# Second residual/output buffer for the per-chunk tail, and an earlier schedule for the head epilogue

A Trainium2 kernel in raw Bass, reviewed for correctness before it was run.

## The reference

~~~python
import numpy as np
import jax
import jax.numpy as jnp
def _softmax(x, axis=-1):
    return jax.nn.softmax(x, axis=axis)
def _gelu(x):
    return jax.nn.gelu(x, approximate=True)
def _silu(x):
    return jax.nn.silu(x)
def _sigmoid(x):
    return jax.nn.sigmoid(x)
def _layernorm(x, axis=-1, eps=1e-5):
    m = jnp.mean(x, axis=axis, keepdims=True)
    v = jnp.var(x, axis=axis, keepdims=True)
    return (x - m) / jnp.sqrt(v + eps)
def _scatter_add(tgt, idx, src, axis=0):
    return tgt.at[idx].add(src)
def _segment_sum(src, seg, n):
    return jax.ops.segment_sum(src, seg, n)
kernel_name = 'mk_adj_resnorm_d1_adj_256_2992c4'
def setup_inputs(seed: int = 0):
    np.random.seed(seed)
    _w = jnp.asarray
    def _rec_inputs():
        import jax
        import jax.numpy as jnp
        _gk = jax.random.key(seed)
        x = -0.000929 + 1 * jax.random.normal(jax.random.fold_in(_gk, 1), (8192, 256), jnp.float32)
        _a = jax.random.bernoulli(jax.random.fold_in(_gk, 2), 0.000976562, (8192, 8192))
        _a = jnp.logical_or(_a, jnp.swapaxes(_a, -1, -2))
        _a = jnp.logical_or(_a, jnp.eye(8192, dtype=bool))
        adj = _a.astype(jnp.int32)
        return x, adj
    x, adj = _rec_inputs()
    def _L0_gnn_setup():
        import jax, jax.numpy as jnp
        import numpy as np
        N = 4096
        IN_F = 256
        OUT_F = 64
        HEADS = 4
        NEG_SLOPE = 0.2
        key = jax.random.key(seed)
        k1, k2, k3, k4 = jax.random.split(key, 4)
        x = jax.random.normal(k1, (N, IN_F), dtype=jnp.float32)
        W = jax.random.normal(k2, (HEADS, IN_F, OUT_F), dtype=jnp.float32) * (1.0 / np.sqrt(IN_F))
        a = jax.random.normal(k3, (HEADS, 2 * OUT_F), dtype=jnp.float32) * (1.0 / np.sqrt(2 * OUT_F))
        adj_matrix = jax.random.randint(k4, (N, N), 0, 2, dtype=jnp.int32)
        return {'x': x, 'W': W, 'a': a, 'adj_matrix': adj_matrix}
    _L0_gnn_all = _L0_gnn_setup()
    _L0_gnn_in = {k: v for k, v in _L0_gnn_all.items() if k in ('W', 'a', )}
    del _L0_gnn_all
    return {
        "x": x,
        "adj": adj,
        "L0_gnn_W": _L0_gnn_in["W"],
        "L0_gnn_a": _L0_gnn_in["a"],
    }
def reference(x, adj, L0_gnn_W, L0_gnn_a):
    import jax
    import jax.numpy as jnp
    def _L0_gnn_ref(x, W, a, adj_matrix):
        import jax, jax.numpy as jnp
        import numpy as np
        N = 4096
        IN_F = 256
        OUT_F = 64
        HEADS = 4
        NEG_SLOPE = 0.2
        heads, in_f, out_f = W.shape
        n = x.shape[0]
        xt = jnp.einsum('ni,hio->hno', x, W)
        src = jnp.einsum('hnf,hf->hn', xt, a[:, :out_f])
        dst = jnp.einsum('hnf,hf->hn', xt, a[:, out_f:])
        e = jax.nn.leaky_relu(src[:, :, None] + dst[:, None, :], NEG_SLOPE)
        mask = (adj_matrix > 0)[None, :, :]
        e = jnp.where(mask, e, -jnp.inf)
        attention = jax.nn.softmax(e, axis=2)
        h_prime = jnp.einsum('hij,hjf->hif', attention, xt)
        return h_prime.transpose(1, 0, 2).reshape(n, heads * out_f)
    x = _layernorm(x + _L0_gnn_ref(x, L0_gnn_W, L0_gnn_a, adj), axis=-1)
    return x
_drawn_inputs = setup_inputs
def setup_inputs(seed=0):
    import zlib
    import numpy as np
    out = dict(_drawn_inputs(seed))
    spreads = {}
    factors = {}
    for name, (base, spread) in spreads.items():
        noise = np.random.default_rng([zlib.crc32(name.encode()), seed]).standard_normal(out[name].shape)
        drawn = base * np.exp(spread * noise) if base else spread * noise
        out[name] = jnp.asarray(drawn.astype(out[name].dtype))
    for name, factor in factors.items():
        out[name] = (out[name] * factor).astype(out[name].dtype)
    return out
~~~

## The kernel before

This version passed the check below.

~~~python
import concourse.bass as bass
from concourse import mybir
from contextlib import ExitStack
def gat_residual_norm(nc: bass.Bass, x: bass.AP, adj: bass.AP, W: bass.AP, a: bass.AP, out: bass.AP):
    fp32 = mybir.dt.float32
    fp16 = mybir.dt.float16
    fp8 = mybir.dt.float8e5
    fp8e4 = mybir.dt.float8e4
    u32 = mybir.dt.uint32
    i32 = mybir.dt.int32
    i8 = mybir.dt.int8
    u8 = mybir.dt.uint8
    ALU = mybir.AluOpType
    ACT = mybir.ActivationFunctionType
    AX = mybir.AxisListType
    PE = [mybir.EngineType.PE]
    RMAX = bass.bass_isa.ReduceOp.max
    P = 128
    N, F = x.shape
    H, _, O = W.shape
    B = 4
    T = 8
    CW = B * P
    RW = T * P
    NG = N // CW
    NC = N // RW
    NP = NC * H
    R = N // P
    KF = F // P
    VO = O + 1
    HV = 4 * VO
    SV = B * HV
    WX = F + 2 * H
    NB = 4
    UN = 2 * NG
    HALF = NG // 2
    SLOPE = 0.2
    EPS = 1e-5
    LOW = 2.0 ** 14
    EDGE = (0x40404040, 0x04040404)
    assert N % RW == 0 and F == KF * P and H == 4 and H * O == F and NG % NB == 0
    ctx = ExitStack()
    with ctx:
        def sb(name, shape, dt):
            return ctx.enter_context(nc.sbuf_tensor(name, shape, dt))
        def sem(name):
            return ctx.enter_context(nc.semaphore(name))
        AT = sb("AT", [P, NG, B, 2, P], u32)
        raw = sb("raw", [P, 4, B, CW], i32)
        nat = sb("nat", [P, 2, CW, B], u8)
        d_all = sb("d_all", [P, R, H], fp32)
        ab = sb("ab", [P, R, H, 2], fp32)
        ident = sb("ident", [P, P], fp32)
        mx = sb("mx", [P, H], fp32)
        M = sb("M", [P, H], fp32)
        rden = sb("rden", [P, T], fp32)
        stats = sb("stats", [P, T, 6], fp32)
        mv = sb("mv", [P, T, 2], fp32)
        rstd = sb("rstd", [P, T], fp32)
        half = sb("half", [P, T], fp32)
        shift = sb("shift", [P, T], fp32)
        big = sb("big", [P, 24144], fp32)
        def words(start, n):
            return big[:, start:start + n]
        Vr = words(0, 8320).bitcast(fp16)
        sgn = words(8320, 4096).bitcast(i8).rearrange("p (n b i) -> p n b i", n=NB, b=B)
        y = words(12416, 2048).rearrange("p (t f) -> p t f", t=T)
        u = words(14464, 1040).rearrange("p (q v) -> p q v", v=VO)
        neg = words(16384, 4096).bitcast(fp8).rearrange("p (n b i) -> p n b i", n=NB, b=B)
        srow = words(20544, 2048).rearrange("p (n i) -> p n i", n=2)
        xt = words(0, R * F).rearrange("p (r h o) -> p r h o", h=H, o=O)
        Vst = [words(16384 + n * 2080, 2080).bitcast(fp16).rearrange("p (h b v) -> p h b v", h=H, b=B) for n in range(2)]
        Wx = words(20544, KF * WX).rearrange("p (k n) -> p k n", k=KF)
        aB = words(21072, H * 2 * O).rearrange("p (h n) -> p h n", h=H)
        prod = words(21584, KF * F).rearrange("p (k h o) -> p k h o", k=KF, h=H)
        sT = words(22096, H * P)[0:R, :].rearrange("r (h p) -> r h p", h=H)
        s_all, dM, tM, tN, tP, e2 = [words(22608 + n * R * H, R * H).rearrange("p (r h) -> p r h", h=H) for n in range(6)]
        e1 = dM
        late = AT[:, HALF:NG].rearrange("p g b s i -> p (g b s i)").bitcast(fp32)
        xg = [late[:, n * B * F:(n + 1) * B * F].rearrange("p (b f) -> p b f", b=B) for n in range(2)]
        xT = [late[:, (2 + n) * B * F:(3 + n) * B * F].rearrange("p (k b q) -> p k b q", k=KF, b=B) for n in range(2)]
        UW = B * H * VO
        U1 = [late[:, n * UW:(n + 1) * UW].rearrange("p (h b v) -> p h b v", b=B, h=H) for n in range(2)]
        U2 = [late[:, (2 + n) * UW:(3 + n) * UW].rearrange("p (h b v) -> p h b v", b=B, h=H) for n in range(2)]
        acc = ctx.enter_context(nc.psum_tensor("acc", [P, 6, 512], fp32))
        tp = ctx.enter_context(nc.psum_tensor("tp", [P, 2, 512], fp32))
        s_dram = nc.dram_tensor("s_rows", [H, N], fp32, kind="Internal").ap()
        v_dram = nc.dram_tensor("v_parts", [H, NG, P, SV], fp16, kind="Internal").ap()
        w_in = sem("w_in")
        a_in = sem("a_in")
        x_in = [sem("x_in0"), sem("x_in1")]
        ident_set = sem("ident_set")
        prod_done = sem("prod_done")
        wx_done = sem("wx_done")
        xTp_done = sem("xTp_done")
        xT_done = sem("xT_done")
        xt_done = sem("xt_done")
        xt_kept = sem("xt_kept")
        mx_done = sem("mx_done")
        M_done = sem("M_done")
        exp_in = sem("exp_in")
        exp_done = sem("exp_done")
        nd_done = sem("nd_done")
        scaled = sem("scaled")
        sTp_done = sem("sTp_done")
        sT_done = sem("sT_done")
        s_out = sem("s_out")
        U1_done = sem("U1_done")
        U2_done = sem("U2_done")
        hi_done = sem("hi_done")
        lo_done = sem("lo_done")
        v_out = [sem("v_out0"), sem("v_out1")]
        v_in = [sem(f"v_in{g}") for g in range(NG)]
        raw_in = [sem(f"raw_in{k}") for k in range(4)]
        conv_done = sem("conv_done")
        tp_done = sem("tp_done")
        at_done = sem("at_done")
        row_in = [sem("row_in0"), sem("row_in1")]
        cmp_done = sem("cmp_done")
        sgn_done = sem("sgn_done")
        pos_done = sem("pos_done")
        neg_done = sem("neg_done")
        sums_done = sem("sums_done")
        part_done = sem("part_done")
        low_done = sem("low_done")
        u_done = sem("u_done")
        wu_done = sem("wu_done")
        join_done = sem("join_done")
        rden_done = sem("rden_done")
        tr_done = sem("tr_done")
        added = sem("added")
        res_in = sem("res_in")
        stats_done = sem("stats_done")
        mv_done = sem("mv_done")
        pow_done = sem("pow_done")
        shift_done = sem("shift_done")
        norm_done = sem("norm_done")
        out_done = sem("out_done")
        pe_passed = sem("pe_passed")
        pool_passed = sem("pool_passed")
        dve_passed = sem("dve_passed")
        block = ctx.enter_context(nc.Block())
        adj_v = adj.rearrange("(c p t) (g w) -> c g p t w", p=P, t=B, w=CW)
        x_v = x.rearrange("(g b p) f -> g p b f", p=P, b=B)
        res_v = x.rearrange("(c t p) f -> c p t f", p=P, t=T)
        out_v = out.rearrange("(c t p) f -> c p t f", p=P, t=T)
        s_v = s_dram.rearrange("h (c w) -> h c w", w=RW)
        sgnu = sgn.bitcast(u8)
        pos = sgn.bitcast(fp8)
        natw = [nat[:, n].rearrange("p w t -> p (w t)").bitcast(fp32) for n in range(2)]
        dflat = d_all[:, :, :].rearrange("p r h -> p (r h)")
        def word(t, n):
            return t[:, n].rearrange("p b i -> p (b i)").bitcast(u32)
        def edges(g):
            return AT[:, g].rearrange("p b s i -> p (b s i)")
        def xt_of(g):
            return xt[:, bass.ds(g * B, B)].rearrange("p b h o -> p h b o")
        def e_row(e, g):
            return e[:, bass.ds(g * B, B), :].rearrange("p b h -> p h b")
        def e_of(e, g):
            return e_row(e, g).unsqueeze(3).broadcast_to([P, H, B, O])
        def V_part(n, part):
            return Vst[n].rearrange("p h b v -> p (h b) v")[:, :, part * VO:(part + 1) * VO]
        def rows_of(U):
            return U.rearrange("p h b v -> p (h b) v")
        def slot(t, cd):
            q = t * 2 + cd
            return q // 3, (q % 3) * 2 * VO
        PIECES = ((0, 6), (6, 12), (12, 15), (15, 16))
        PART_OF_ROWS = (0, 0, 0, 1, 1, 1, 2, 2)
        def acc_piece(piece, part):
            q0, q1 = PIECES[piece]
            n = min(3, q1 - q0)
            v = acc[:, q0 // 3:(q1 + 2) // 3, 0:n * 2 * VO].rearrange("p k (s n) -> p k s n", s=n)
            return v[:, :, :, part * VO:(part + 1) * VO]
        def u_piece(piece):
            q0, q1 = PIECES[piece]
            n = min(3, q1 - q0)
            return u[:, q0:q1, :].rearrange("p (k s) v -> p k s v", s=n)
        def scalar_blocks(g):
            return B - g % 2
        def made_at(first, s):
            if not first:
                return [s // 2] if s % 2 == 0 else []
            if s < NG:
                return [k - UN for k in range(NG, UN) if (k - NG) * 2 // 3 == s]
            return [k for k in range(UN) if k * 3 // 2 == s - NG]
        def kept_at(first, after_first, s):
            if first:
                return [k for z in range(max(0, s - 2), s - 1) for k in made_at(True, z)]
            if s < 3:
                return [k - UN for z in range(s + 4 * NG - (2 if after_first else 3), s + 4 * NG - (1 if after_first else 2))
                        if z < 4 * NG for k in made_at(after_first, z)]
            return made_at(False, s - 3)
        @block.sync
        def _(sp):
            for k in range(KF):
                sp.dma_start(Wx[:, k, 0:F].rearrange("p (h o) -> p h o", h=H),
                             W[:, k * P:(k + 1) * P, :].rearrange("h p o -> p h o")).then_inc(w_in, 16)
            sp.dma_start(aB, a.rearrange("(q h) n -> q h n", q=1).broadcast_to([P, H, 2 * O])).then_inc(a_in, 16)
            def load(c, u):
                sp.wait_ge(conv_done, c * UN + u + 1)
                sp.dma_start(raw[:, u % 4], adj_v[2 * c + u % 2, u // 2]).then_inc(raw_in[u % 4], 16)
            with sp.Fori(0, NG // 4) as i:
                for n in range(4):
                    sp.wait_ge(xTp_done, 4 * i + n + 1)
                    sp.dma_start(xg[n % 2], x_v[4 * i + n]).then_inc(x_in[n % 2], 16)
                    sp.wait_ge(conv_done, 4 * i + n + 1)
                    sp.dma_start(raw[:, n], adj_v[n % 2, 2 * i + n // 2]).then_inc(raw_in[n], 16)
            for k in range(NG, NG + 4):
                load(0, k)
            def load_rows(c, h):
                sp.dma_start(srow[:, h % 2, :], s_v[h, c].partition_broadcast(P)).then_inc(row_in[h % 2], 16)
            def load_V(h, g):
                sp.dma_start(Vr[:, g * SV:(g + 1) * SV], v_dram[h, g]).then_inc(v_in[g], 16)
            sp.wait_ge(s_out, 16)
            load_rows(0, 0)
            with sp.Fori(0, HALF) as i:
                for n in range(2):
                    sp.wait_ge(lo_done, 2 * i + n + 3)
                    sp.dma_start(v_dram[:, 2 * i + n].rearrange("h p v -> p h v"),
                                 Vst[n].rearrange("p h b v -> p h (b v)")).then_inc(v_out[n], 16)
            sp.wait_ge(lo_done, NG + 2)
            sp.wait_ge(U2_done, 2 * NG)
            sp.wait_ge(hi_done, 2 * NG)
            for g in range(NG):
                sp.wait_ge(v_out[g % 2], 16 * (g // 2 + 2))
                load_V(0, g)
            def chunk(c, first=False, more=2):
                for h in range(H):
                    for g in range(NG):
                        s = h * NG + g
                        z = s - 2
                        if not (first and z < 0) and not (more == 0 and h == H - 1 and g >= 2):
                            sp.wait_ge(sums_done, 4 * NG * c + z + 5)
                            load_V((z // NG + 1) % H, z % NG)
                        if g == 3 and h < H - 1:
                            load_rows(c, h + 1)
                        if g == 3 and h == H - 1 and more:
                            load_rows(c + 1, 0)
                        for k in made_at(first, s):
                            ahead = (k + 4) // UN + 1
                            if ahead <= more:
                                load(c + ahead, (k + 4) % UN)
            chunk(0, first=True)
            with sp.Fori(1, NC - 2) as c:
                chunk(c)
            chunk(NC - 2, more=1)
            chunk(NC - 1, more=0)
        @block.gpsimd
        def _(pool):
            nc.gpsimd.memset(ident[:, :], 0.0).then_inc(ident_set, 1)
            pool.wait_ge(ident_set, 1)
            nc.gpsimd.affine_select(out=ident[:, :], in_=ident[:, :], compare_op=ALU.not_equal, fill=1.0,
                                    base=0, pattern=[[-1, P]], channel_multiplier=1).then_inc(ident_set, 1)
            nc.gpsimd.memset(half[:, :], -0.5).then_inc(ident_set, 1)
            pool.wait_ge(mx_done, 1)
            nc.gpsimd.partition_all_reduce(M[:, :], mx[:, :], P, RMAX).then_inc(M_done, 1)
            with pool.Fori(0, NG // 2) as i:
                for n in range(2):
                    g = 2 * i + n
                    pool.wait_ge(scaled, 2)
                    pool.wait_ge(lo_done, g + 1)
                    nc.gpsimd.tensor_tensor(out=U2[n][:, :, :, 0:O], in0=xt_of(g), in1=e_of(e2, g),
                                            op=ALU.mult).then_inc(U2_done, 1)
                    nc.gpsimd.tensor_copy(U2[n][:, :, :, O], e_row(e2, g)).then_inc(U2_done, 1)
            def load_res(c):
                pool.dma_start(y[:, :, :], res_v[c]).then_inc(res_in, 16)
            def deviation(c):
                pool.wait_ge(mv_done, c + 1)
                pool.sem_inc(pool_passed, 1)
                nc.gpsimd.tensor_scalar(rstd[:, :], mv[:, :, 1], EPS, None, ALU.add).then_inc(pow_done, 1)
                pool.wait_ge(pow_done, 2 * c + 1)
                nc.gpsimd.tensor_tensor(out=rstd[:, :], in0=rstd[:, :], in1=half[:, :], op=ALU.pow).then_inc(pow_done, 1)
                nc.gpsimd.tensor_scalar(shift[:, :], mv[:, :, 0], -1.0, None, ALU.mult).then_inc(shift_done, 1)
                pool.wait_ge(pow_done, 2 * c + 2)
                pool.wait_ge(shift_done, 2 * c + 1)
                nc.gpsimd.tensor_tensor(out=shift[:, :], in0=shift[:, :], in1=rstd[:, :], op=ALU.mult).then_inc(shift_done, 1)
            def store(c):
                pool.wait_ge(norm_done, T * c + T)
                pool.dma_start(out_v[c], y[:, :, :]).then_inc(out_done, 16)
            pool.wait_ge(lo_done, NG + 2)
            pool.wait_ge(U2_done, 2 * NG)
            load_res(0)
            def chunk(c):
                deviation(c - 1)
                store(c - 1)
                pool.wait_ge(out_done, 16 * c)
                load_res(c)
            with pool.Fori(1, NC) as c:
                chunk(c)
            deviation(NC - 1)
            store(NC - 1)
            pool.wait_ge(out_done, 16 * NC)
        @block.scalar
        def _(act):
            with act.Fori(0, NG // 2) as i:
                for n in range(2):
                    g = 2 * i + n
                    act.wait_ge(xTp_done, g + 3)
                    act.wait_ge(xt_done, g + 1)
                    nc.scalar.activation(xT[n].rearrange("p k b q -> p (k b q)"),
                                         acc[:, 0:2, :].rearrange("p k n -> p (k n)"), ACT.Copy).then_inc(xT_done, 1)
            act.wait_ge(sTp_done, 1)
            act.wait_ge(wx_done, 2)
            nc.scalar.activation(sT.rearrange("r h p -> r (h p)"), acc[0:R, 0, 0:H * P], ACT.Copy).then_inc(sT_done, 1)
            act.wait_ge(sT_done, 1)
            act.dma_start(s_dram.rearrange("h (r p) -> r h p", p=P), sT).then_inc(s_out, 16)
            act.wait_ge(exp_in, 4)
            nc.scalar.activation(e2, dM, ACT.Exp, scale=SLOPE).then_inc(exp_done, 1)
            act.wait_ge(exp_done, 1)
            nc.scalar.activation(e1, dM, ACT.Exp).then_inc(exp_done, 1)
            nc.scalar.activation(ab[:, :, :, 0], tN, ACT.Exp).then_inc(exp_done, 1)
            nc.scalar.activation(ab[:, :, :, 1], tP, ACT.Exp).then_inc(exp_done, 1)
            act.sem_inc(v_out[0], 16)
            act.sem_inc(v_out[1], 16)
            with act.Fori(0, NG // 2) as i:
                for n in range(2):
                    g = 2 * i + n
                    act.wait_ge(U1_done, 2 * g + 2)
                    act.wait_ge(U2_done, 2 * g + 2)
                    act.wait_ge(v_out[n], 16 * i + 16)
                    nc.scalar.activation(V_part(n, 0), rows_of(U1[n]), ACT.Copy, scale=1.0 / LOW).then_inc(hi_done, 1)
                    nc.scalar.activation(V_part(n, 2), rows_of(U2[n]), ACT.Copy, scale=1.0 / LOW).then_inc(hi_done, 1)
            def sign(g, h, b):
                r = (g * B + b) * H + h
                return nc.scalar.activation(sgn[:, g % NB, b, :], srow[:, h % 2, :], ACT.Sign,
                                            bias=dflat[:, r:r + 1], scale=-1.0)
            def low(p, part):
                if part < 2:
                    act.wait_ge(part_done, 2 * p + part + 1)
                else:
                    act.wait_ge(sums_done, (p + 1) * NG + 4)
                if part == 0:
                    act.wait_ge(added, p + 1)
                for piece in ((0,), (1,), (2, 3))[part]:
                    ins = nc.scalar.activation(u_piece(piece), acc_piece(piece, 1), ACT.Copy, scale=1.0 / LOW)
                ins.then_inc(low_done, 1)
            def normalise(c, ts):
                act.wait_ge(shift_done, 2 * c + 2)
                for t in ts:
                    nc.scalar.activation(y[:, t, :], y[:, t, :], ACT.Identity, bias=shift[:, t:t + 1],
                                         scale=rstd[:, t:t + 1]).then_inc(norm_done, 1)
            def chunk(c, first=False):
                for h in range(H):
                    p = c * H + h
                    act.wait_ge(row_in[h % 2], 32 * c + 16 * (h // 2 + 1))
                    for g in range(NG):
                        act.wait_ge(sums_done, p * NG + g + 1)
                        for b in range(scalar_blocks(g)):
                            ins = sign(g, h, b)
                            if b == scalar_blocks(g) - 1:
                                ins.then_inc(sgn_done, 1)
                            if g == 2 and b > 0 and not (first and h == 0):
                                low(p - 1, b - 1)
                        if g in (12, 13, 14, 15) and h == 0 and not first:
                            normalise(c - 1, (2 * g - 24, 2 * g - 23))
            act.wait_ge(nd_done, 1)
            act.wait_ge(lo_done, NG + 2)
            act.wait_ge(U2_done, 2 * NG)
            chunk(0, first=True)
            with act.Fori(1, NC) as c:
                chunk(c)
            for part in range(3):
                low(NP - 1, part)
            normalise(NC - 1, range(T))
        @block.vector
        def _(dve):
            dve.sem_inc(xTp_done, 2)
            dve.sem_inc(xt_done, 2)
            dve.sem_inc(conv_done, 4)
            dve.sem_inc(sums_done, 4)
            dve.sem_inc(neg_done, 4)
            dve.sem_inc(u_done, 3)
            dve.sem_inc(added, 1)
            dve.sem_inc(lo_done, 2)
            dve.sem_inc(xt_kept, 1)
            dve.sem_inc(at_done, 2)
            dve.sem_inc(tp_done, 2)
            dve.sem_inc(xT_done, 1)
            dve.wait_ge(w_in, 16 * KF)
            dve.wait_ge(a_in, 16)
            wv = Wx[:, :, 0:F].rearrange("p k (h o) -> p k h o", h=H)
            for n in range(2):
                for k in range(KF):
                    if n and k == 0:
                        dve.wait_ge(wx_done, 1)
                    nc.vector.tensor_tensor(out=prod[:, k], in0=wv[:, k], in1=aB[:, :, n * O:(n + 1) * O],
                                            op=ALU.mult).then_inc(prod_done, 1)
                dve.wait_ge(prod_done, KF * (n + 1))
                nc.vector.tensor_reduce(Wx[:, :, F + n * H:F + (n + 1) * H], prod, AX.X, ALU.add).then_inc(wx_done, 1)
            def leave(g):
                dve.wait_ge(xt_done, g + 3)
                nc.vector.tensor_copy(xt[:, bass.ds(g * B, B)].rearrange("p b h o -> p b (h o)"), acc[:, 2:2 + B, 0:F])
                nc.vector.tensor_copy(s_all[:, bass.ds(g * B, B), :], acc[:, 2:2 + B, F:F + H])
                nc.vector.tensor_copy(d_all[:, bass.ds(g * B, B), :], acc[:, 2:2 + B, F + H:WX]).then_inc(xt_kept, 1)
            def convert(k, u, plane):
                dve.wait_ge(raw_in[u % 4], 16 * (k // 4) + 16 if isinstance(k, int) else 4 * (k - u % 4) + 16)
                dve.wait_ge(tp_done, k + 1)
                dve.sem_inc(dve_passed, 1)
                to = nat[:, u % 2].rearrange("p (z w) t -> p z t w", z=2)
                of = raw[:, u % 4].rearrange("p t (z w) -> p z t w", z=2)
                if plane == 0:
                    nc.vector.tensor_scalar(to.bitcast(fp8e4), of, 0.0, 1.0, ALU.is_gt, ALU.add, saturate=False).then_inc(conv_done, 1)
                else:
                    nc.vector.tensor_scalar(to, of, 0.0, 59.0, ALU.is_gt, ALU.add).then_inc(conv_done, 1)
            def keep(k, u, plane, fresh=False, n=0, g=0):
                dve.wait_ge(tp_done, k + 3)
                if not fresh:
                    z = (g - u // 2) % NG
                    dve.wait_ge(pos_done if z == 0 else neg_done, n + 1 if z == 0 else n - z + 5)
                to = AT[:, u // 2, :, u % 2, :]
                of = tp[:, u % 2, :].bitcast(u32).rearrange("p (b i) -> p b i", b=B)
                if fresh:
                    nc.vector.tensor_scalar(to, of, EDGE[0], None, ALU.bitwise_and).then_inc(at_done, 1)
                else:
                    nc.vector.scalar_tensor_tensor(out=to, in0=to, scalar=EDGE[1 - plane], in1=of,
                                                   op0=ALU.bitwise_and, op1=ALU.bitwise_or).then_inc(at_done, 1)
            for g in range(NG):
                convert(g, g, 0)
                leave(g)
                if g:
                    keep(g - 1, g - 1, 0, fresh=True)
            dve.wait_ge(xt_kept, NG + 1)
            nc.vector.tensor_reduce(mx[:, :], d_all[:, :, :].rearrange("p r h -> p h r"), AX.X, ALU.max).then_inc(mx_done, 1)
            keep(NG - 1, NG - 1, 0, fresh=True)
            dve.wait_ge(M_done, 1)
            Mb = M[:, :].unsqueeze(1).broadcast_to([P, R, H])
            nc.vector.tensor_tensor(out=dM, in0=d_all[:, :, :], in1=Mb, op=ALU.subtract).then_inc(exp_in, 1)
            nc.vector.tensor_tensor(out=tM, in0=s_all, in1=Mb, op=ALU.add).then_inc(exp_in, 1)
            dve.wait_ge(exp_in, 2)
            nc.vector.tensor_scalar(dflat, dflat, -1.0, None, ALU.mult).then_inc(nd_done, 1)
            nc.vector.tensor_scalar(tN, tM, 1.0 - SLOPE, 0.0, ALU.mult, ALU.min).then_inc(exp_in, 1)
            nc.vector.tensor_scalar(tP, tM, SLOPE - 1.0, 0.0, ALU.mult, ALU.min).then_inc(exp_in, 1)
            dve.wait_ge(exp_done, 4)
            nc.vector.tensor_scalar(e1, e1, LOW, None, ALU.mult).then_inc(scaled, 1)
            nc.vector.tensor_scalar(e2, e2, LOW, None, ALU.mult).then_inc(scaled, 1)
            dve.wait_ge(scaled, 2)
            def table1(g, n):
                nc.vector.tensor_tensor(out=U1[n][:, :, :, 0:O], in0=xt_of(g), in1=e_of(e1, g), op=ALU.mult).then_inc(U1_done, 1)
                nc.vector.tensor_copy(U1[n][:, :, :, O], e_row(e1, g)).then_inc(U1_done, 1)
            def lows(g, n):
                dve.wait_ge(hi_done, 2 * g + 2)
                nc.vector.scalar_tensor_tensor(out=V_part(n, 1), in0=V_part(n, 0), scalar=-LOW, in1=rows_of(U1[n]),
                                               op0=ALU.mult, op1=ALU.add)
                nc.vector.scalar_tensor_tensor(out=V_part(n, 3), in0=V_part(n, 2), scalar=-LOW, in1=rows_of(U2[n]),
                                               op0=ALU.mult, op1=ALU.add).then_inc(lo_done, 1)
            table1(0, 0)
            with dve.Fori(0, HALF - 1) as i:
                table1(2 * i + 1, 1)
                lows(2 * i, 0)
                dve.wait_ge(lo_done, 2 * i + 3)
                table1(2 * i + 2, 0)
                lows(2 * i + 1, 1)
                dve.wait_ge(lo_done, 2 * i + 4)
            table1(NG - 1, 1)
            lows(NG - 2, 0)
            lows(NG - 1, 1)
            dve.wait_ge(lo_done, NG + 2)
            for n in range(2):
                dve.wait_ge(v_out[n], 16 * (HALF + 1))
            def compares(n, g, h):
                dve.wait_ge(sums_done, n + 1)
                for b in range(scalar_blocks(g), B):
                    r = (g * B + b) * H + h
                    ins = nc.vector.tensor_scalar(sgnu[:, g % NB, b, :], srow[:, h % 2, :], dflat[:, r:r + 1], 255.0,
                                                  ALU.is_gt, ALU.mult)
                ins.then_inc(cmp_done, 1)
            def masks_of(n, g, plane, cmps, kept):
                dve.wait_ge(at_done, kept)
                dve.wait_ge(cmp_done, cmps)
                dve.wait_ge(sgn_done, n + 1)
                nc.vector.scalar_tensor_tensor(out=word(sgn, g % NB), in0=word(sgn, g % NB), scalar=EDGE[plane], in1=edges(g),
                                               op0=ALU.bitwise_and, op1=ALU.bitwise_and).then_inc(pos_done, 1)
            def rest_of(n, g, plane, kept):
                dve.wait_ge(at_done, kept)
                dve.wait_ge(sums_done, n + 1)
                dve.wait_ge(pos_done, n + 1)
                nc.vector.scalar_tensor_tensor(out=word(neg, g % NB), in0=edges(g), scalar=EDGE[plane], in1=word(sgn, g % NB),
                                               op0=ALU.bitwise_and, op1=ALU.bitwise_xor).then_inc(neg_done, 1)
            def high(p, part):
                dve.wait_ge(low_done, 3 * p + part + 1)
                for piece in ((0,), (1,), (2, 3))[part]:
                    ins = nc.vector.tensor_tensor(out=u_piece(piece), in0=u_piece(piece), in1=acc_piece(piece, 0), op=ALU.add)
                ins.then_inc(u_done, 1)
            def weigh(p, ec, eh):
                dve.wait_ge(u_done, 3 * p + 6)
                w = ab[:, bass.ds(ec * T, T), eh, :]
                u4 = u.rearrange("p (t c) v -> p t c v", c=2)
                nc.vector.tensor_tensor(out=u4, in0=u4, in1=w.unsqueeze(3).broadcast_to([P, T, 2, VO]),
                                        op=ALU.mult).then_inc(wu_done, 1)
            def join(p):
                dve.wait_ge(wu_done, p + 1)
                u4 = u.rearrange("p (t c) v -> p t c v", c=2)
                nc.vector.tensor_tensor(out=u4[:, :, 0], in0=u4[:, :, 0], in1=u4[:, :, 1], op=ALU.add).then_inc(join_done, 1)
            def inverse(p):
                dve.wait_ge(join_done, p + 1)
                nc.vector.reciprocal(rden[:, :], u.rearrange("p (t c) v -> p t c v", c=2)[:, :, 0, O]).then_inc(rden_done, 1)
            def divide(p):
                dve.wait_ge(rden_done, p + 1)
                u4 = u.rearrange("p (t c) v -> p t c v", c=2)
                nc.vector.tensor_tensor(out=u4[:, :, 1, 0:O], in0=u4[:, :, 0, 0:O],
                                        in1=rden[:, :].unsqueeze(2).broadcast_to([P, T, O]), op=ALU.mult).then_inc(tr_done, 1)
            def add_on(p, ec, eh):
                dve.wait_ge(res_in, 16 * ec + 16)
                dve.wait_ge(tr_done, p + 1)
                u4 = u.rearrange("p (t c) v -> p t c v", c=2)
                yh = y[:, :, eh * O:(eh + 1) * O]
                nc.vector.tensor_tensor(out=yh, in0=yh, in1=u4[:, :, 1, 0:O], op=ALU.add).then_inc(added, 1)
            def moments(c, ts):
                dve.wait_ge(added, 4 * c + 5)
                for t in ts:
                    nc.vector.bn_stats(stats[:, t, :], y[:, t, :]).then_inc(stats_done, 1)
            def spread(c):
                dve.wait_ge(stats_done, T * c + T)
                dve.sem_inc(dve_passed, 1)
                for t in range(T):
                    ins = nc.vector.bn_aggr(mv[:, t, :], stats[:, t, :])
                ins.then_inc(mv_done, 1)
            def chunk(c, plane, first=False, after_first=False, more=True):
                last = [UN * c + 2 * g + 4 for g in range(NG)]
                for h in range(H):
                    dve.wait_ge(row_in[h % 2], 32 * c + 16 * (h // 2 + 1))
                    for g in range(NG):
                        s = h * NG + g
                        n = c * H * NG + s
                        p = c * H + h - 1
                        ec, eh = (c - 1, H - 1) if h == 0 else (c, h - 1)
                        ended = not (first and h == 0)
                        masks_of(n, g, plane, c * H * HALF + h * HALF + (g + 1) // 2, last[g])
                        if g < NG - 1:
                            if scalar_blocks(g + 1) < B:
                                compares(n + 1, g + 1, h)
                        for k in kept_at(first, after_first, s):
                            if k < 0:
                                keep(UN * (c + 1) + k, k + UN, plane, first, n, g)
                                last[(k + UN) // 2] = UN * (c + 1) + k + 3
                            elif more:
                                keep(UN * (c + 1) + k, k, 1 - plane, False, n, g)
                                last[k // 2] = UN * (c + 1) + k + 3
                        if g == 2:
                            rest_of(n, g, plane, last[g])
                        for k in made_at(first, s):
                            if k < 0:
                                convert(UN * (c + 1) + k, k + UN, plane)
                            elif more:
                                convert(UN * (c + 1) + k, k, 1 - plane)
                        if g != 2:
                            rest_of(n, g, plane, last[g])
                        if ended:
                            if g == 2:
                                for part in range(3):
                                    high(p, part)
                            if g == 3:
                                weigh(p, ec, eh)
                            if g == 4:
                                join(p)
                            if g == 5:
                                inverse(p)
                            if g == 6:
                                divide(p)
                            if g == 7:
                                add_on(p, ec, eh)
                        if h == 0 and not first:
                            if g == 8:
                                moments(c - 1, range(0, 4))
                            if g == 9:
                                moments(c - 1, range(4, T))
                            if g == 10:
                                spread(c - 1)
            chunk(0, 0, first=True)
            chunk(1, 1, after_first=True)
            with dve.Fori(1, NC // 2 - 1) as i:
                chunk(2 * i, 0)
                chunk(2 * i + 1, 1)
            chunk(NC - 2, 0)
            chunk(NC - 1, 1, more=False)
            for part in range(3):
                high(NP - 1, part)
            weigh(NP - 1, NC - 1, H - 1)
            join(NP - 1)
            inverse(NP - 1)
            divide(NP - 1)
            add_on(NP - 1, NC - 1, H - 1)
            moments(NC - 1, range(T))
            spread(NC - 1)
        @block.tensor
        def _(pe):
            pe.wait_ge(ident_set, 3)
            def turn_x(g, n, i):
                pe.wait_ge(x_in[n], 16 * i + 16)
                pe.wait_ge(xT_done, g + 1)
                for k in range(KF):
                    for b in range(B):
                        ins = nc.tensor.transpose(acc[:, k, b * P:(b + 1) * P], xg[n][:, b, k * P:(k + 1) * P], ident[:, :])
                ins.then_inc(xTp_done, 1)
            def project(g, n):
                pe.wait_ge(xT_done, g + 2)
                pe.wait_ge(xt_kept, g + 1)
                for b in range(B):
                    for k in range(KF):
                        ins = nc.tensor.matmul(acc[:, 2 + b, 0:WX], xT[n][:, k, b, :], Wx[:, k, :],
                                               start=(k == 0), stop=(k == KF - 1))
                ins.then_inc(xt_done, 1)
            def turn_masks(k, u):
                pe.wait_ge(conv_done, k + 5)
                pe.wait_ge(at_done, k + 1)
                for b in range(B):
                    ins = nc.tensor.transpose(tp[:, u % 2, b * P:(b + 1) * P], natw[u % 2][:, b * P:(b + 1) * P], ident[:, :])
                ins.then_inc(tp_done, 1)
            turn_x(0, 0, 0)
            pe.wait_ge(wx_done, 2)
            with pe.Fori(0, NG // 2 - 1) as i:
                turn_x(2 * i + 1, 1, i)
                project(2 * i, 0)
                turn_masks(2 * i, 0)
                turn_x(2 * i + 2, 0, i + 1)
                project(2 * i + 1, 1)
                turn_masks(2 * i + 1, 1)
            turn_x(NG - 1, 1, NG // 2 - 1)
            project(NG - 2, 0)
            turn_masks(NG - 2, 0)
            project(NG - 1, 1)
            turn_masks(NG - 1, 1)
            pe.wait_ge(xt_kept, NG + 1)
            for h in range(H):
                ins = nc.tensor.transpose(acc[0:R, 0, h * P:(h + 1) * P], s_all[:, :, h], ident[:, :])
            ins.then_inc(sTp_done, 1)
            pe.wait_ge(sT_done, 1)
            def sums(p, g):
                pe.wait_ge(neg_done, p * NG + g + 5)
                pe.wait_ge(v_in[g], 16 * p + 16)
                pe.sem_inc(pe_passed, 1)
                opened = set()
                def add(b, cd, t):
                    m = (pos, neg)[cd]
                    k, o = slot(t, cd)
                    opens = g == 0 and k not in opened
                    opened.add(k)
                    v = g * SV + b * HV + cd * 2 * VO
                    return nc.tensor.matmul(acc[:, k, o:o + 2 * VO], m[:, g % NB, b, t * P:(t + 1) * P], Vr[:, v:v + 2 * VO],
                                            start=opens, stop=False, skip_group_check=True)
                if g in (0, NG - 1):
                    for t in range(T):
                        if g == 0 and t in (0, 3, 6):
                            pe.wait_ge(u_done, 3 * p + PART_OF_ROWS[t] + 1)
                            pe.sem_inc(pe_passed, 1)
                        for b in range(B):
                            for cd in range(2):
                                ins = add(b, cd, t)
                        if g == NG - 1 and t in (2, 5):
                            ins.then_inc(part_done, 1)
                else:
                    for b in range(B):
                        for cd in range(2):
                            for t in range(T):
                                ins = add(b, cd, t)
                ins.then_inc(sums_done, 1)
            def one_pass(p, units):
                for g in range(NG):
                    for k, u in units(g):
                        turn_masks(k, u)
                    sums(p, g)
            for h in range(H):
                one_pass(h, lambda g, h=h: [(UN + k, k % UN) for k in made_at(True, h * NG + g)])
            with nc.Fori(H, NP - H, engines=PE, hint_back_edge=True) as p:
                one_pass(p, lambda g: [((p + H) * HALF + g // 2, g // 2)] if g % 2 == 0 else [])
            with nc.Fori(NP - H, NP, engines=PE, hint_back_edge=True) as p:
                one_pass(p, lambda g: [])
_INS = ['x', 'adj', 'L0_gnn_W', 'L0_gnn_a']
_OUTS = [((8192, 256), 'float32')]
def kernel(**inputs):
    import numpy as _np
    import concourse.bacc as _bacc
    from concourse import mybir as _mybir
    from concourse.bass_utils import run_bass_kernel_spmd as _run
    nc = _bacc.Bacc("TRN2", target_bir_lowering=False, num_devices=1)
    arrays, args = {}, []
    for name in _INS:
        a = _np.ascontiguousarray(inputs[name])
        arrays[f"in_{name}_dram"] = a
        args.append(nc.dram_tensor(f"in_{name}_dram", a.shape, _mybir.dt.from_np(a.dtype), kind="ExternalInput").ap())
    for i, (shape, dtype) in enumerate(_OUTS):
        dt = _mybir.dt.from_np(_np.dtype(dtype))
        args.append(nc.dram_tensor(f"out_{i}_dram", shape, dt, kind="ExternalOutput").ap())
    gat_residual_norm(nc, *args)
    r = _run(nc, [arrays], core_ids=[0])
    return r.results[0]["out_0_dram"]
~~~

## The change

The residual rows and the normalised output of a 1024-row chunk get two alternating SBUF buffers, so the residual of the next chunk is already resident while the previous chunk is still being normalised and stored. With the buffer no longer shared, ScalarE's normalisation moves from the first head of the next chunk to its second head, one row block per group. The PSUM evacuation on VectorE and the chain weigh, join, inverse, divide, add_on start one group earlier, and ScalarE's part of the evacuation one sign block earlier within g=2, so TensorE gets its accumulator banks back sooner.

~~~diff
--- before.py
+++ after.py
@@ -58,14 +58,14 @@
         mv = sb("mv", [P, T, 2], fp32)
         rstd = sb("rstd", [P, T], fp32)
         half = sb("half", [P, T], fp32)
         shift = sb("shift", [P, T], fp32)
-        big = sb("big", [P, 24144], fp32)
+        big = sb("big", [P, 26192], fp32)
         def words(start, n):
             return big[:, start:start + n]
         Vr = words(0, 8320).bitcast(fp16)
         sgn = words(8320, 4096).bitcast(i8).rearrange("p (n b i) -> p n b i", n=NB, b=B)
-        y = words(12416, 2048).rearrange("p (t f) -> p t f", t=T)
+        y = [words(start, 2048).rearrange("p (t f) -> p t f", t=T) for start in (12416, 24144)]
         u = words(14464, 1040).rearrange("p (q v) -> p q v", v=VO)
         neg = words(16384, 4096).bitcast(fp8).rearrange("p (n b i) -> p n b i", n=NB, b=B)
         srow = words(20544, 2048).rearrange("p (n i) -> p n i", n=2)
         xt = words(0, R * F).rearrange("p (r h o) -> p r h o", h=H, o=O)
@@ -263,10 +263,10 @@
                     pool.wait_ge(lo_done, g + 1)
                     nc.gpsimd.tensor_tensor(out=U2[n][:, :, :, 0:O], in0=xt_of(g), in1=e_of(e2, g),
                                             op=ALU.mult).then_inc(U2_done, 1)
                     nc.gpsimd.tensor_copy(U2[n][:, :, :, O], e_row(e2, g)).then_inc(U2_done, 1)
-            def load_res(c):
-                pool.dma_start(y[:, :, :], res_v[c]).then_inc(res_in, 16)
+            def load_res(c, n):
+                pool.dma_start(y[n], res_v[c]).then_inc(res_in, 16)
             def deviation(c):
                 pool.wait_ge(mv_done, c + 1)
                 pool.sem_inc(pool_passed, 1)
                 nc.gpsimd.tensor_scalar(rstd[:, :], mv[:, :, 1], EPS, None, ALU.add).then_inc(pow_done, 1)
@@ -275,23 +275,26 @@
                 nc.gpsimd.tensor_scalar(shift[:, :], mv[:, :, 0], -1.0, None, ALU.mult).then_inc(shift_done, 1)
                 pool.wait_ge(pow_done, 2 * c + 2)
                 pool.wait_ge(shift_done, 2 * c + 1)
                 nc.gpsimd.tensor_tensor(out=shift[:, :], in0=shift[:, :], in1=rstd[:, :], op=ALU.mult).then_inc(shift_done, 1)
-            def store(c):
+            def store(c, n):
                 pool.wait_ge(norm_done, T * c + T)
-                pool.dma_start(out_v[c], y[:, :, :]).then_inc(out_done, 16)
+                pool.dma_start(out_v[c], y[n]).then_inc(out_done, 16)
             pool.wait_ge(lo_done, NG + 2)
             pool.wait_ge(U2_done, 2 * NG)
-            load_res(0)
-            def chunk(c):
-                deviation(c - 1)
-                store(c - 1)
-                pool.wait_ge(out_done, 16 * c)
-                load_res(c)
-            with pool.Fori(1, NC) as c:
-                chunk(c)
-            deviation(NC - 1)
-            store(NC - 1)
+            load_res(0, 0)
+            load_res(1, 1)
+            def chunk(c, n):
+                deviation(c)
+                store(c, n)
+                pool.wait_ge(out_done, 16 * c + 16)
+                load_res(c + 2, n)
+            with pool.Fori(0, NC // 2 - 1) as i:
+                chunk(2 * i, 0)
+                chunk(2 * i + 1, 1)
+            for c in (NC - 2, NC - 1):
+                deviation(c)
+                store(c, c % 2)
             pool.wait_ge(out_done, 16 * NC)
         @block.scalar
         def _(act):
             with act.Fori(0, NG // 2) as i:
@@ -335,14 +338,14 @@
                     act.wait_ge(added, p + 1)
                 for piece in ((0,), (1,), (2, 3))[part]:
                     ins = nc.scalar.activation(u_piece(piece), acc_piece(piece, 1), ACT.Copy, scale=1.0 / LOW)
                 ins.then_inc(low_done, 1)
-            def normalise(c, ts):
+            def normalise(c, n, ts):
                 act.wait_ge(shift_done, 2 * c + 2)
                 for t in ts:
-                    nc.scalar.activation(y[:, t, :], y[:, t, :], ACT.Identity, bias=shift[:, t:t + 1],
+                    nc.scalar.activation(y[n][:, t, :], y[n][:, t, :], ACT.Identity, bias=shift[:, t:t + 1],
                                          scale=rstd[:, t:t + 1]).then_inc(norm_done, 1)
-            def chunk(c, first=False):
+            def chunk(c, n, first=False):
                 for h in range(H):
                     p = c * H + h
                     act.wait_ge(row_in[h % 2], 32 * c + 16 * (h // 2 + 1))
                     for g in range(NG):
@@ -350,21 +353,23 @@
                         for b in range(scalar_blocks(g)):
                             ins = sign(g, h, b)
                             if b == scalar_blocks(g) - 1:
                                 ins.then_inc(sgn_done, 1)
-                            if g == 2 and b > 0 and not (first and h == 0):
-                                low(p - 1, b - 1)
-                        if g in (12, 13, 14, 15) and h == 0 and not first:
-                            normalise(c - 1, (2 * g - 24, 2 * g - 23))
+                            if g == 2 and b < 3 and not (first and h == 0):
+                                low(p - 1, b)
+                        if h == 1 and g >= 8 and not first:
+                            normalise(c - 1, 1 - n, (g - 8,))
             act.wait_ge(nd_done, 1)
             act.wait_ge(lo_done, NG + 2)
             act.wait_ge(U2_done, 2 * NG)
-            chunk(0, first=True)
-            with act.Fori(1, NC) as c:
-                chunk(c)
+            chunk(0, 0, first=True)
+            with act.Fori(0, NC // 2 - 1) as i:
+                chunk(2 * i + 1, 1)
+                chunk(2 * i + 2, 0)
+            chunk(NC - 1, 1)
             for part in range(3):
                 low(NP - 1, part)
-            normalise(NC - 1, range(T))
+            normalise(NC - 1, (NC - 1) % 2, range(T))
         @block.vector
         def _(dve):
             dve.sem_inc(xTp_done, 2)
             dve.sem_inc(xt_done, 2)
@@ -500,18 +505,18 @@
                 dve.wait_ge(rden_done, p + 1)
                 u4 = u.rearrange("p (t c) v -> p t c v", c=2)
                 nc.vector.tensor_tensor(out=u4[:, :, 1, 0:O], in0=u4[:, :, 0, 0:O],
                                         in1=rden[:, :].unsqueeze(2).broadcast_to([P, T, O]), op=ALU.mult).then_inc(tr_done, 1)
-            def add_on(p, ec, eh):
+            def add_on(p, ec, eh, n):
                 dve.wait_ge(res_in, 16 * ec + 16)
                 dve.wait_ge(tr_done, p + 1)
                 u4 = u.rearrange("p (t c) v -> p t c v", c=2)
-                yh = y[:, :, eh * O:(eh + 1) * O]
+                yh = y[n][:, :, eh * O:(eh + 1) * O]
                 nc.vector.tensor_tensor(out=yh, in0=yh, in1=u4[:, :, 1, 0:O], op=ALU.add).then_inc(added, 1)
-            def moments(c, ts):
+            def moments(c, n, ts):
                 dve.wait_ge(added, 4 * c + 5)
                 for t in ts:
-                    nc.vector.bn_stats(stats[:, t, :], y[:, t, :]).then_inc(stats_done, 1)
+                    nc.vector.bn_stats(stats[:, t, :], y[n][:, t, :]).then_inc(stats_done, 1)
             def spread(c):
                 dve.wait_ge(stats_done, T * c + T)
                 dve.sem_inc(dve_passed, 1)
                 for t in range(T):
@@ -527,8 +532,10 @@
                         p = c * H + h - 1
                         ec, eh = (c - 1, H - 1) if h == 0 else (c, h - 1)
                         ended = not (first and h == 0)
                         masks_of(n, g, plane, c * H * HALF + h * HALF + (g + 1) // 2, last[g])
+                        if ended and g == 1:
+                            high(p, 0)
                         if g < NG - 1:
                             if scalar_blocks(g + 1) < B:
                                 compares(n + 1, g + 1, h)
                         for k in kept_at(first, after_first, s):
@@ -537,36 +544,33 @@
                                 last[(k + UN) // 2] = UN * (c + 1) + k + 3
                             elif more:
                                 keep(UN * (c + 1) + k, k, 1 - plane, False, n, g)
                                 last[k // 2] = UN * (c + 1) + k + 3
-                        if g == 2:
-                            rest_of(n, g, plane, last[g])
                         for k in made_at(first, s):
                             if k < 0:
                                 convert(UN * (c + 1) + k, k + UN, plane)
                             elif more:
                                 convert(UN * (c + 1) + k, k, 1 - plane)
-                        if g != 2:
-                            rest_of(n, g, plane, last[g])
+                        rest_of(n, g, plane, last[g])
                         if ended:
+                            if g == 1:
+                                high(p, 1)
+                                high(p, 2)
                             if g == 2:
-                                for part in range(3):
-                                    high(p, part)
+                                weigh(p, ec, eh)
                             if g == 3:
-                                weigh(p, ec, eh)
+                                join(p)
                             if g == 4:
-                                join(p)
+                                inverse(p)
                             if g == 5:
-                                inverse(p)
+                                divide(p)
                             if g == 6:
-                                divide(p)
-                            if g == 7:
-                                add_on(p, ec, eh)
+                                add_on(p, ec, eh, 1 - plane if h == 0 else plane)
                         if h == 0 and not first:
                             if g == 8:
-                                moments(c - 1, range(0, 4))
+                                moments(c - 1, 1 - plane, range(0, 4))
                             if g == 9:
-                                moments(c - 1, range(4, T))
+                                moments(c - 1, 1 - plane, range(4, T))
                             if g == 10:
                                 spread(c - 1)
             chunk(0, 0, first=True)
             chunk(1, 1, after_first=True)
@@ -580,10 +584,10 @@
             weigh(NP - 1, NC - 1, H - 1)
             join(NP - 1)
             inverse(NP - 1)
             divide(NP - 1)
-            add_on(NP - 1, NC - 1, H - 1)
-            moments(NC - 1, range(T))
+            add_on(NP - 1, NC - 1, H - 1, 1)
+            moments(NC - 1, 1, range(T))
             spread(NC - 1)
         @block.tensor
         def _(pe):
             pe.wait_ge(ident_set, 3)
~~~

## The check

The check is the build for the chip, then a run in the instruction-level simulator with its race detector on. The run must end, and the outputs must be finite and agree with the reference within bounds. The ways it can end:

A. it passes
B. a data race: two accesses to the same memory (SBUF, PSUM or DRAM) that nothing orders, a PSUM bank conflict among them
C. a semaphore race: a wait that different increments can meet, or an increment or clear that is not ordered with a wait and can change what the wait sees
D. deadlock or hang: instructions wait on each other for ever, whether the build finds the cycle, the simulator stops, or the run times out
E. NaN or inf turns up in an output or on the way
F. wrong values: finite, but they differ from the reference by more than the check allows
G. a read of memory that was never written or still holds another tile's data, or an access out of bounds
H. the build refuses the kernel: no space, an operand or instruction that the hardware rules do not allow, or a check of the builder such as low-precision accumulation
I. the chip stops the program with an error

## The review, before the run

**Space.** `big` grows to 26192 words, 104768 bytes per partition. With AT 65536, raw 32768, nat 4096 and about 4000 for the rest, the total is near 211200 bytes. The usable limit is about 212992, so it fits with little slack. `y[1]` at 24144 begins where `e2` ends (22608 + 6·256), so it overlaps nothing. `y[0]` overlaps `xt`, and its first load still follows the `lo_done` and `U2_done` waits.

**Buffer parity.** ScalarE runs chunks 0, (1,2), (3,4), (5,6), 7 with n = c%2 and normalises buffer 1−n for c−1. VectorE uses `1 - plane if h == 0 else plane`, and plane equals c%2. GpSimd stores 0..5 in its loop and loads 2..7, then stores 6 and 7. All agree.

**Reuse of y[n].** `load_res(c + 2, n)` follows `pool.wait_ge(out_done, 16 * c + 16)`, with one store in flight. The last two stores overlap, but the only later wait takes the full total of 128. Safe.

**rstd, shift, mv.** `deviation(c+1)` follows `store(c)`, which waited for all 8T-counted `norm_done` increments up to chunk c. `spread(c+1)` is ordered after `deviation(c)` through `shift_done`, ScalarE's normalise and a later `sgn_done`. Safe.

**PSUM.** Parts cover banks 0–1, 2–3 and 4–5. `low` waits for `part_done` or `sums_done`, `high` waits for `low_done`, and TensorE reopens a part after `u_done`. While VectorE reads banks 0–1, ScalarE may read 2–3; no bank is shared.

**Deadlock.** `high(p, 0)` now blocks VectorE at g=1, before `rest_of` of that group. It needs `low(p,0)`, hence the first rows of `sums(p,15)`. Those need `rest_of(p,15)`, which is already issued, and mask transposes whose converts and keeps are earlier on VectorE. ScalarE at g=2 needs only sums through (p,14) before its first `low`. At g=2 in chunk 0, `convert(20)` needs `turn_masks(18)`, hence `sums(0,0)` and `keep(16)`; both precede it. No cycle was found. Normalising at h=1, g≥8 needs `spread` at h=0, g=10, which does not depend on it.

**u.** `low(p,0)` still waits for `added`, and the epilogue order is unchanged. Safe.

**res_in: least trusted.** Previously `load_res(c)` was issued only after chunk c−1 was stored, so its predecessor's wait had passed and one load was in flight. The prologue now issues `load_res(0, 0)` and `load_res(1, 1)` back to back, both with `.then_inc(res_in, 16)`. VectorE waits `dve.wait_ge(res_in, 16 * ec + 16)`, which is 16 for ec=0, and then reads and writes `y[0]`.

A GpSimd DMA's 16 is made of separate completions from 16 engines. Eight from each load also reach 16 while half of `y[0]` is missing. The Trainium skill's "DMA: Bandwidth & Descriptors" warns of exactly this and asks for one semaphore per in-flight slot; issuing both from one queue does not order their completions. Nothing else orders load 0's completion before load 1's increments or before the first `add_on`.

The long delay before that `add_on` makes wrong data unlikely, but it is not an ordering edge. The rest of the kernel splits its semaphores for this reason: `x_in` and `row_in` have two, `raw_in` four, `v_in` sixteen.

Later loads are safe. `load_res(c+2)` follows the normalise at h=1, g=15, hence sums (h=1, g=11), hence VectorE past `add_on` at h=1, g=6, which waited for load c+1. Only the first pair is ambiguous. The repair is a `res_in` pair indexed by n, with thresholds counted per buffer.

**Numerics.** Arithmetic, shapes and dtypes are unchanged. Both buffers are fully loaded before use if the waits mean what they say.

The remaining doubt is whether the detector treats one GpSimd queue as completing in order, in which case the version passes.

A 0.27, B 0.05, C 0.59, D 0.03, E 0.01, F 0.01, G 0.01, H 0.02, I 0.01

Forecast: C.

## The result

The version failed with a semaphore race.

~~~text
SemaphoreRace: DVE (I-3883) waits for semaphore $164 res_in >= 16, which can be met by Pool (I-1339) (incremented it to 16) and also by Pool (I-1340) (incremented it to 32): on hardware the wait may pass after either.
~~~

## The repair

A later version passed the same check. Against the failing version:

~~~diff
--- before.py
+++ after.py
@@ -129,7 +129,7 @@
         rden_done = sem("rden_done")
         tr_done = sem("tr_done")
         added = sem("added")
-        res_in = sem("res_in")
+        res_in = [sem("res_in0"), sem("res_in1")]
         stats_done = sem("stats_done")
         mv_done = sem("mv_done")
         pow_done = sem("pow_done")
@@ -265,7 +265,7 @@
                                             op=ALU.mult).then_inc(U2_done, 1)
                     nc.gpsimd.tensor_copy(U2[n][:, :, :, O], e_row(e2, g)).then_inc(U2_done, 1)
             def load_res(c, n):
-                pool.dma_start(y[n], res_v[c]).then_inc(res_in, 16)
+                pool.dma_start(y[n], res_v[c]).then_inc(res_in[n], 16)
             def deviation(c):
                 pool.wait_ge(mv_done, c + 1)
                 pool.sem_inc(pool_passed, 1)
@@ -507,7 +507,7 @@
                 nc.vector.tensor_tensor(out=u4[:, :, 1, 0:O], in0=u4[:, :, 0, 0:O],
                                         in1=rden[:, :].unsqueeze(2).broadcast_to([P, T, O]), op=ALU.mult).then_inc(tr_done, 1)
             def add_on(p, ec, eh, n):
-                dve.wait_ge(res_in, 16 * ec + 16)
+                dve.wait_ge(res_in[n], 8 * (ec - n) + 16)
                 dve.wait_ge(tr_done, p + 1)
                 u4 = u.rearrange("p (t c) v -> p t c v", c=2)
                 yh = y[n][:, :, eh * O:(eh + 1) * O]
~~~

## Why

The fault lies in the GpSimd prologue together with one shared semaphore. The changed code issues

`load_res(0, 0)`
`load_res(1, 1)`

with no wait between them. Both run `pool.dma_start(y[n], res_v[c]).then_inc(res_in, 16)`, so two loads into two different buffers are in flight on the one `res_in`.

VectorE's `add_on` waits `dve.wait_ge(res_in, 16 * ec + 16)`. For chunk 0 that is 16. The two loads together supply 32, and 16 of those do not identify a load. The threshold was meant to say "load 0 has landed in `y[0]`". It really says "16 increments have come from either load".

The tool's message fits this. I-1339 and I-1340 are consecutive on Pool and take `res_in` to 16 and then to 32. The first two increments of `res_in` in Pool's program are the two prologue loads. A wait at 16 belongs to `ec` = 0, which four calls have: heads 1, 2 and 3 of chunk 0, and head 0 of chunk 1. The message does not say which of these I-3883 is.

The earlier version used the same threshold and the same single semaphore, yet passed. There `load_res(c)` came after `store(c - 1)` and `pool.wait_ge(out_done, 16 * c)`. The store needed the normalised chunk c−1, hence every `add_on` of that chunk. The wait for load c−1 had therefore passed before load c began. The second buffer removed that order for the first pair only.

In the failing version the later loads keep it:
- `load_res(c + 2, n)` follows the store of chunk c.
- That store needs ScalarE's last normalise, at h=1, g=15 of chunk c+1. With the preset of 4 on `sums_done`, this comes after sums of g=11 in that head.
- Those sums need `rest_of` at g=11, which VectorE issues after `add_on` at g=6. That `add_on` waits for load c+1.

For the last chunk's normalise in the tail no further load follows.

The repair makes `res_in` a pair, increments `res_in[n]`, and waits `dve.wait_ge(res_in[n], 8 * (ec - n) + 16)`. All three changes are needed. For n=0 and `ec` = 0, 2, 4, 6 the threshold is 16, 32, 48, 64. For n=1 and `ec` = 1, 3, 5, 7 it is the same series. Each buffer receives four loads, 64 increments, so the counts match.

The next load on one semaphore comes only after the store of the chunk that used that buffer, hence after all four of its `add_on` waits. Each threshold can then be met by one load only. This cures the ordering and does not merely quiet the check.

The repair touches nothing else. The larger `big`, the buffer parity in `normalise`, `add_on` and `moments`, the earlier `high`/`weigh`/`join` schedule and the later normalise are the same in the version that passed, so none of them fails the check by itself.

The evidence does not settle whether the simulated data were wrong in the failing run. The message reports an ambiguous wait, not stale bytes.

## On a chip

It could do harm: the skill page "DMA: Bandwidth & Descriptors" says that two DMAs in flight on one semaphore can fill the count together, and reports stale partitions seen on trn2 in another program. Here VectorE could then add into parts of `y[0]` that load 0 has still to overwrite. By the code, much work precedes the first `add_on`, so both loads would usually have landed by then; this kernel was not run on a chip.

## The review in hindsight

The review was right. The deciding step was to ask of the two back-to-back prologue loads what a count of 16 proves: "Eight from each load also reach 16 while half of `y[0]` is missing." It then looked for another edge between load 0's completion and the first `add_on`, found none, and refused to take the long delay as one.

It also compared with the earlier version, where the predecessor's wait had already passed, and closed the later loads by walking from `load_res(c+2)` back to `add_on` at g=6. That confined the fault to the first pair, which is the pair in the message. Its proposed repair, "a `res_in` pair indexed by n, with thresholds counted per buffer", is the one that passed.

Its stated doubt was whether the detector lets one GpSimd queue complete in order. The result answers it for this pair: the detector does not.

One slip in wording: it speaks of "8T-counted `norm_done` increments", while the line waits for `T * c + T`, eight increments per chunk. The conclusion drawn there does not depend on it.

## What to carry to other kernels

When a buffer is doubled so that a load can be issued earlier, check whether the wait that was removed also kept one DMA at a time on the load's semaphore. For each threshold, list every increment that can be outstanding when the wait runs; if two DMAs can supply it, give each buffer its own semaphore and count per buffer, then check that each buffer's next load is issued after the wait for its previous one. Look at the prologue separately from the steady loop: here only the first two loads were unordered. Issuing both DMAs from one queue does not order their completions.
